# A change to a kernel

A Trainium2 kernel in raw Bass. Each change is traced through the code before it is run; then its result is given, and at the end why.

## The inputs

From the reference program:

~~~python
kernel_name = 'mk_flamingo_gated_d2_seqx_r4_3c956f'
~~~

The reference program's inputs, by name, type and shape:

~~~text
x: float32 [4, 512, 512]
ctx_1024: float32 [4, 512, 256]
g_xattn: float32 [2]
g_ffn: float32 [2]
L0_xattn_in_proj_w: float32 [512, 256]
L0_xattn_conv_w: float32 [512, 4]
L0_xattn_conv_b: float32 [512]
L0_xattn_x_proj_w: float32 [48, 512]
L0_xattn_dt_proj_w: float32 [512, 16]
L0_xattn_dt_proj_b: float32 [512]
L0_xattn_A_log: float32 [512, 16]
L0_xattn_D: float32 [512]
L0_ffn_gate_w: float32 [2048, 512]
L0_ffn_gate_b: float32 [2048]
L0_ffn_val_w: float32 [2048, 512]
L0_ffn_val_b: float32 [2048]
L0_ffn_out_w: float32 [512, 2048]
L0_ffn_out_b: float32 [512]
L1_xattn_Wq: float32 [512, 2048]
L1_xattn_Wk: float32 [256, 2048]
L1_xattn_Wv: float32 [256, 2048]
L1_xattn_Wo: float32 [2048, 512]
L1_xattn_gq: float32 [128]
L1_xattn_gk: float32 [128]
L1_ffn_gate_up_proj: float32 [4, 512, 1024]
L1_ffn_down_proj: float32 [4, 512, 512]
~~~

## The kernel

This version passes the check below. Parts that the changes do not touch are left out, as marked.

~~~python
import concourse.bass as bass
from concourse import mybir
from contextlib import ExitStack
F32 = mybir.dt.float32
BF16 = mybir.dt.bfloat16
ALU = mybir.AluOpType
ACT = mybir.ActivationFunctionType
AXX = mybir.AxisListType.X
VE = bass.BassVectorEngine
AE = bass.BassScalarEngine
TE = bass.BassTensorEngine
GE = bass.BassGpSimd
NB, L, DX, DC = 4, 512, 512, 256
NS, DR = 16, 16
HID = 2048
NH, HD = 16, 128
GH = 2
NG = NH // GH
GW = GH * HD
NE, IE = 4, 512
MAGIC = 12582912.0
EPS = 1e-5
NDMA = 140
UW = 18560
# ... lines 25 to 30 left out
        self.ap, self.free = ap, []
class Ring:
    def __init__(self, aps):
        self.slots, self.n = [Slot(a) for a in aps], 0
    def take(self):
        s = self.slots[self.n % len(self.slots)]
        self.n += 1
        free, s.free = s.free, []
        return s, free
class Program:
# ... lines 41 to 50 left out
    def pe(self, f, *args, deps=(), **kw):
        return self.put("pe", f, args, kw, deps)
    def dve(self, f, *args, deps=(), **kw):
        return self.put("dve", f, args, kw, deps)
    def act(self, f, *args, deps=(), **kw):
        return self.put("act", f, args, kw, deps)
    def pool(self, f, *args, deps=(), **kw):
        return self.put("pool", f, args, kw, deps)
    def dma(self, dst, src, deps=(), eng="sp"):
        n = len(self.dmas)
        deps = list(deps)
        if n >= NDMA:
            deps.append(self.dmas[n - NDMA])
        h = self.put(eng, "dma", (dst, src), {}, deps)
        h.sig = True
        h.sem, h.val = n % NDMA, 16 * (n // NDMA + 1)
        self.dmas.append(h)
        return h
    def last(self, *engs):
        return [self.q[e][-1][0] for e in engs if self.q[e]]
# ... lines 71 to 77 left out
    def emit(self, eng, e, esem, dsem):
        seen = {}
        for h, f, args, kw, deps in self.q[eng]:
            need = {}
            for d in deps:
                key = d.eng if d.sem is None else d.sem
# ... lines 84 to 94 left out
def flamingo(nc, A, out):
    ctx = ExitStack()
    with ctx:
        def sb(name, shape, dt=F32):
            return ctx.enter_context(nc.sbuf_tensor("s_" + name, shape, dt))
        P = Program()
# ... lines 101 to 115 stand in the diff
        xpw = sb("xpw", [128, 4, 48])
        dtw = sb("dtw", [16, DX])
        wqg = sb("wqg", [128, 4, HID], BF16)
        wqv = sb("wqv", [128, 4, HID], BF16)
# ... lines 120 to 126 stand in the diff
        dl = sb("dl", [128, 4, L])
        du = sb("du", [128, 4, L])
        M = sb("M", [128, 5120])
        xd = M[0:48, 4200:4712]
        bcs = [sb(f"bc{i}", [128, 2, L]) for i in range(2)]
        st = sb("st", [128, 64])
        U = sb("U", [128, UW])
        banks = [ctx.enter_context(nc.psum_tensor(f"p_{i}", [128, 512], F32)) for i in range(8)]
        ring = first = Ring(banks[4:8])
        Y = Ring(banks[0:4]).slots
# ... lines 137 to 144 left out
        h1 = pool(GE.memset, identf[:], 0.0)
        h1 = pool(GE.affine_select, out=identf[:], in_=identf[:], compare_op=ALU.not_equal, fill=1.0, base=0,
                  pattern=[[-1, 128]], channel_multiplier=1, deps=[h1])
        h_id = pool(GE.tensor_copy, identb[:], identf[:], deps=[h1])
        def load_batch(b, deps=()):
            hx = dma(xr[b % 2][:], A["x"][b].rearrange("(t p) d -> p t d", p=128), deps)
            hc = dma(cT[b % 2][:], A["ctxT"][b].rearrange("(t p) l -> p t l", p=128), deps)
            return hx, hc
        h_ip = dma(ipw[:], A["ipwT"].rearrange("(t p) e -> p t e", p=128))
        loaded = {0: load_batch(0)}
# ... lines 155 to 159 left out
        h_ob = dma(obt[:], A["out_b"].partition_broadcast(128))
# ... lines 161 to 163 left out
        h_ob = dve(VE.tensor_scalar, obt[:], obt[:], gts[:, 2:3], None, ALU.mult, deps=[h_ob, h_th])
        h_gqk = dve(VE.tensor_tensor, gqk[:, 0:1], gqk[:, 0:1], gqk[:, 1:2], ALU.mult, deps=[h_gq, h_gk])
        h_gqk = dve(VE.tensor_scalar, gqk[:, 0:1], gqk[:, 0:1], HD ** -0.5, None, ALU.mult, deps=[h_gqk])
        def rowstat(src, dst, h, tmp):
            a = dve(VE.bn_stats, tmp[:, 0:6], src, deps=h)
            a = dve(VE.bn_aggr, dst, tmp[:, 0:6], deps=[a])
            a = dve(VE.tensor_scalar, dst[:, 1:2], dst[:, 1:2], EPS, None, ALU.add, deps=[a])
            return pool(GE.tensor_tensor, dst[:, 1:2], dst[:, 1:2], mhalf[:, 0:1], ALU.pow, deps=[a, hm])
        def quantize():
# ... lines 173 to 178 stand in the diff
                v = A[name].rearrange("(t p) h -> p t h", p=128)
                hs = []
                for c in range(4):
                    dst = stg[(4 * w + c) % NST]
                    fr = loads[4 * w + c - NST][1] if 4 * w + c >= NST else []
# ... lines 184 to 188 left out
                    ha = act(AE.activation, junk, dst, ACT.Abs, accum_out=wab[:, 4 * w + c:4 * w + c + 1],
                             deps=[hl, ha])
                    hs.append(ha)
                    yield
                hr = dve(VE.tensor_reduce, wab[:, 12 + w:13 + w], wab[:, 4 * w:4 * w + 4], AXX, ALU.add, deps=hs)
                s, fr = ring.take()
                hp = pe(TE.matmul, s.ap[:, 0:1], onesf, wab[:, 12 + w:13 + w], start=True, stop=True,
                        deps=[h01, hr, *fr])
# ... lines 197 to 202 stand in the diff
                for c in range(4):
                    src = stg[(4 * w + c) % NST]
                    if w < 2:
                        dst = (wqg, wqv)[w][:, c, :]
                    else:
                        dst = wqo[:, 4 * c:4 * c + 4, :].rearrange("p t h -> p (t h)")
                    hb = dve(VE.tensor_scalar, dst, src, thr[:, 2 * w + 1:2 * w + 2], None, ALU.is_lt, deps=[ht])
                    hq = dve(VE.scalar_tensor_tensor, dst, src, thr[:, 2 * w:2 * w + 1], dst, ALU.is_gt,
                             ALU.subtract, deps=[hb])
# ... lines 212 to 217 stand in the diff
            hx, hc = loaded[b]
            x, c = xr[b % 2], cT[b % 2]
            xs = M[:, 0:2060].rearrange("p (t l) -> p t l", t=4)
# ... lines 221 to 227 stand in the diff
                s, fr = ring.take()
                for k in range(2):
                    hp = pe(TE.matmul, s.ap[:, :], ipw[:, k, t * 128:(t + 1) * 128], c[:, k, :], start=(k == 0),
                            stop=(k == 1), deps=[h_ip, hc, *fr])
                ha = act(AE.copy, xs[:, t, 3:515], s.ap[:, :], deps=[hp, *old])
# ... lines 233 to 281 left out
            for n in range(NS):
                bs, fr = bring.take()
                hb = [dma(bs.ap[:, i, :], bcd[b, i * NS + n].partition_broadcast(128), [hbc, *fr]) for i in range(2)]
                for g in range(2):
# ... lines 286 to 298 left out
                    h2 = dve(VE.tensor_tensor_scan, hs, a.ap, w.ap, 0.0, ALU.mult, ALU.add, deps=[h1, hmul, *he])
                    a.free.append(h2)
                    yield
                    hmul = dve(VE.tensor_tensor, wv, hs.rearrange("p (t l) -> p t l", t=2), rep(bs.ap[:, 1, :], 2),
                               ALU.mult, deps=[h2, hb[1]])
                    if b:
                        yv = u[:, 2 * g:2 * g + 2, :]
                        hy = dve(VE.tensor_tensor, yv, yv, wv, ALU.add, deps=[hmul, *hys])
                        hys = [*hys[-3:], hy]
                    else:
                        for t in range(2):
                            hy = pe(TE.matmul, Y[2 * g + t].ap[:, :], identf[:], wv[:, t, :], start=(n == 0),
                                    stop=(n == NS - 1), deps=[hmul, h_id])
# ... lines 312 to 318 stand in the diff
                hn = dve(VE.tensor_scalar, M1[:, t, :], x[:, t, :], st[:, 8 * t:8 * t + 1], st[:, 8 * t + 1:8 * t + 2],
                         ALU.subtract, ALU.mult, deps=[hst, *old])
                hzs.append(act(AE.activation, M1[:, t, :], M1[:, t, :], ACT.Silu, deps=[hn]))
            yield
# ... lines 323 to 335 left out
            for lt in range(4):
                s, fr = ring.take()
                for t in range(4):
                    hp = pe(TE.transpose, s.ap[:, t * 128:(t + 1) * 128], M0[:, t, lt * 128:(lt + 1) * 128], identf[:],
                            deps=[*hys, h_id, *fr])
                h1 = dve(VE.scalar_tensor_tensor, x[:, lt, :], s.ap[:, :], gts[:, 0:1], x[:, lt, :], ALU.mult, ALU.add,
# ... lines 342 to 348 stand in the diff
            (U[:, o:o + 1024], 4), (U[:, o + 1024:o + 1536], 2), (U[:, o + 1536:o + 2048], 2),
            (U[:, o + 2048:o + 3072], GH))) for o in (15488, 12288)])
        wv = {n: A[n].rearrange("(k p) n -> p k n", p=128) for n in ("Wq", "Wk", "Wv", "Wo")}
        pend = {}
        def fetch(b, g, deps):
            w, fr = wr.take()
            cs = slice(g * GW, (g + 1) * GW)
            deps = [*deps, *fr]
            hw = [dma(w.ap[1], wv["Wk"][:, :, cs], deps), dma(w.ap[2], wv["Wv"][:, :, cs], deps),
                  dma(w.ap[0], wv["Wq"][:, :, cs], deps), dma(w.ap[3], wv["Wo"][:, g * GH:(g + 1) * GH, :], deps)]
            pend[b, g] = (w, (hw[2], hw[0], hw[1], hw[3]))
        def quant(src, amax, dst, tmp, sc, dep, mul):
            a = dve(VE.tensor_scalar, sc[:, 0:1], amax, mul, EPS, ALU.mult, ALU.max, deps=dep)
            a = dve(VE.reciprocal, sc[:, 1:2], sc[:, 0:1], deps=[a])
            a = dve(VE.tensor_scalar, sc[:, 1:2], sc[:, 1:2], 127.0 * mul, None, ALU.mult, deps=[a])
# ... lines 364 to 432 stand in the diff
                    sv = s.ap[:, 0:256].bitcast(BF16)
                    for k in range(4):
                        hp = pe(TE.transpose, sv[:, k * 128:(k + 1) * 128],
                                hqs.ap[:, (4 * k4 + k) * 128:(4 * k4 + k + 1) * 128], identb[:], deps=[hq, *fr])
                    hc = act(AE.copy, ht_.ap[:, 4 * k4:4 * k4 + 4, :].rearrange("p k t -> p (k t)"), sv,
# ... lines 438 to 499 stand in the diff
            hn = dve(VE.tensor_scalar, tp.ap, x[:, t, :], q[:, 8 * t:8 * t + 1], q[:, 8 * t + 1:8 * t + 2],
                     ALU.subtract, ALU.mult, deps=[hst, *frt, *old])
            def turn():
                s, fr = ring.take()
                for k in range(4):
                    hp = pe(TE.transpose, s.ap[:, k * 128:(k + 1) * 128], tp.ap[:, k * 128:(k + 1) * 128], identf[:],
                            deps=[hn, h_id, *fr])
                tp.free.append(hp)
                hc = act(AE.copy, xT[:, :, t * 128:(t + 1) * 128],
                         s.ap[:, :].rearrange("p (k t) -> p k t", k=4), deps=[hp, *old])
                s.free.append(hc)
                return hc
            return turn
        nr = Ring([U[:, i * GW:(i + 1) * GW] for i in range(4)])
        sqr = Ring([U[:, 1024 + i * 512:1536 + i * 512] for i in range(GH)])
        kT = U[:, 2048:3072].rearrange("p (h t) -> p h t", h=GH)
        V = U[:, 3072:4096].rearrange("p (t n) -> p t n", t=4)
        axT = U[:, 4096:6144].rearrange("p (k t) -> p k t", k=4)
        OT = U[:, 6144:7168].rearrange("p (h t) -> p h t", h=GH)
        Pm = U[:, 7168:9216].rearrange("p (t n) -> p t n", t=4)
        PT = U[:, 9216:11264].rearrange("p (t n) -> p t n", t=4)
# ... lines 521 to 531 stand in the diff
                    for k in range(4):
                        hp = pe(TE.matmul, s.ap[:, :], w.ap[0][:, k, hd * 128:(hd + 1) * 128], axT[:, k, :],
                                start=(k == 0), stop=(k == 3), deps=[*S["hxT"], hw[0], *fr])
                    sq, frs = sqr.take()
                    h1 = act(AE.activation, sq.ap, s.ap[:, :], ACT.Square, deps=[hp, *frs, *S["old"]])
# ... lines 537 to 542 stand in the diff
                s, fr = ring.take()
                for hd in range(GH):
                    sq, h1 = S["sq"][hd]
                    for t in range(4):
                        hp = pe(TE.matmul, s.ap[:, 4 * hd + t:4 * hd + t + 1], sq.ap[:, t * 128:(t + 1) * 128],
                                ones[:], start=True, stop=True, deps=[h1, h0, *fr])
                    sq.free.append(hp)
                S["sq"] = []
                h1 = dve(VE.tensor_scalar, rq, s.ap[:, 0:4 * GH], 1.0 / HD, EPS, ALU.mult, ALU.add,
# ... lines 552 to 558 stand in the diff
                        hp = pe(TE.matmul, s.ap[:, 0:GW], c[:, k, t * 128:(t + 1) * 128], w.ap[1][:, k, :],
                                start=(k == 0), stop=(k == 1), deps=[hcx, hw[1], *fr])
                    nm, frn = nr.take()
                    h1 = act(AE.activation, nm.ap, s.ap[:, 0:GW], ACT.Square, deps=[hp, *frn, *S["old"]])
                    qs = aq[:, 32 + GH * t:32 + GH * t + GH]
                    h2 = dve(VE.tensor_reduce, qs, nm.ap.rearrange("p (h d) -> p h d", h=GH), AXX, ALU.add,
                             deps=[h1, *S["old"]])
                    h3 = dve(VE.tensor_scalar, qs, qs, 1.0 / HD, EPS, ALU.mult, ALU.add, deps=[h2])
                    h4 = pool(GE.tensor_tensor, qs, qs, mhalf[:, 0:GH], ALU.pow, deps=[h3, hm])
                    h5 = dve(VE.tensor_tensor, nm.ap.rearrange("p (h d) -> p h d", h=GH),
                             s.ap[:, 0:GW].rearrange("p (h d) -> p h d", h=GH),
                             qs.unsqueeze(2).to_broadcast([128, GH, HD]), ALU.mult, deps=[h4])
                    s.free.append(h5)
                    S["nk"].append((nm, h5))
                    if t % 2:
                        yield 1
            def turn_k():
# ... lines 576 to 583 stand in the diff
                             deps=[hp, h_gqk, *S["kq"], *S["old"]])
# ... lines 585 to 591 stand in the diff
                        hp = pe(TE.matmul, s.ap[:, 0:GW], c[:, k, t * 128:(t + 1) * 128], w.ap[2][:, k, :],
                                start=(k == 0), stop=(k == 1), deps=[hcx, hw[2], *fr])
                    hc = act(AE.copy, V[:, t, :], s.ap[:, 0:GW], deps=[hp, *S["pv"], *S["old"]])
                    s.free.append(hc)
                    S["hv"].append(hc)
                    if t % 2:
                        yield 1
            def scores(hd):
                mx, sm, rc = (aq[:, 64 + 16 * hd + 4 * i:68 + 16 * hd + 4 * i] for i in range(3))
                out_ = []
                for t in range(4):
# ... lines 603 to 609 left out
                    h2 = act(AE.activation, Pm[:, t, :], s.ap[:, :], ACT.Exp, bias=mx[:, t:t + 1], scale=rqt,
                             accum_out=sm[:, t:t + 1], deps=[h1, *S["pm"], *S["old"]])
                    s.free.append(h2)
                    h3 = dve(VE.reciprocal, rc[:, t:t + 1], sm[:, t:t + 1], deps=[h2])
# ... lines 614 to 617 left out
                S["rq"] = [h2]
                S["lasts"] = hp
            def turn_p():
                S["hpt"] = []
# ... lines 622 to 629 stand in the diff
                    if kt % 2:
                        yield 1
                S["pm"] = [hp]
            def mix(hd):
                s, fr = ring.take()
                for kt in range(4):
                    hp = pe(TE.matmul, s.ap[:, :], V[:, kt, hd * 128:(hd + 1) * 128], PT[:, kt, :],
                            start=(kt == 0), stop=(kt == 3), deps=[S["hpt"][kt], *S["hv"], *fr])
                S["pt"] = [hp]
                hc = act(AE.copy, OT[:, hd, :], s.ap[:, :], deps=[hp, *S["ot"], *S["old"]])
# ... lines 640 to 646 stand in the diff
                        hp = pe(TE.matmul, s.ap[:, :], OT[:, hd, t * 128:(t + 1) * 128], w.ap[3][:, hd, :],
                                start=(hd == 0), stop=(hd == GH - 1), deps=[*ho, hw[3], *fr])
                    h_x[b][t] = dve(VE.scalar_tensor_tensor, x[:, t, :], s.ap[:, :], gts[:, 1:2], x[:, t, :], ALU.mult,
                                    ALU.add, deps=[hp, h_x[b][t], h_th, *S["hxT"]])
                    s.free.append(h_x[b][t])
                    if t % 2:
# ... lines 653 to 707 stand in the diff
                S["pv"] = [mix(1)]
# ... lines 709 to 724 stand in the diff
                        wqo[:, 8 * i:8 * i + 8, :].bitcast(F32).rearrange("p k n -> p (k n)").rearrange(
                            "p (k n) -> p k n", k=4)) for i, w1 in enumerate((wqg, wqv))])
            old_w = P.last("pe")
            x3v = x3d.rearrange("(t j e) d -> e t j d", e=NE, j=128)
# ... lines 729 to 737 left out
            tmp = Ring([M[:, 1024 + i * 512:1536 + i * 512] for i in range(4)])
            state = {}
            def rows(e, bs):
                if e not in state:
                    state[e] = [*xq_.take(), *xTr.take(), [], []]
                    if e < 2:
                        state[e][1] = [*state[e][1], *h_x3[NB - 2 + e]]
                xs, fr, xt, frx, turns, hT = state[e]
                hx = fetch_x(e, xs, fr, bs)
                turns += [layer_T(xs.ap, hx[i], xt.ap, tmp, st, frx, b) for i, b in enumerate(bs)]
# ... lines 748 to 757 left out
        def moe(rows, turn, state, fetch_w, ws):
# ... lines 759 to 764 left out
            for e in range(NE):
# ... lines 766 to 790 left out
                for b in range(NB):
# ... lines 792 to 795 left out
                    h1 = dve(VE.scalar_tensor_tensor, x[:, b, :], s.ap[:, :], gts[:, 3:4], x[:, b, :], ALU.mult, ALU.add,
                             deps=[hp, *hT, h_th])
                    s.free.append(h1)
                    xs.free.append(dma(ov[e, :, b, :], x[:, b, :], [h1]))
                it_read = [hp]
# ... lines 801 to 832 stand in the diff
        block = ctx.enter_context(nc.Block())
        @block.tensor
        def _(e):
            P.emit("pe", e, esem, dsem)
        @block.vector
        def _(e):
            P.emit("dve", e, esem, dsem)
        @block.scalar
        def _(e):
            P.emit("act", e, esem, dsem)
        @block.gpsimd
        def _(e):
            P.emit("pool", e, esem, dsem)
        @block.sync
        def _(e):
            P.emit("sp", e, esem, dsem)
            for d in P.dmas[-NDMA:]:
                e.wait_ge(dsem[d.sem], d.val)
def kernel(**inputs):
    import numpy as np
    import concourse.bacc as bacc
# ... lines 854 to 862 stand in the diff
        "x": i["x"], "ctxT": i["ctx_1024"].transpose(0, 2, 1), "g_xattn": i["g_xattn"], "g_ffn": i["g_ffn"],
        "ipwT": i["L0_xattn_in_proj_w"].T,
        "xpwT": i["L0_xattn_x_proj_w"].T, "dtwT": i["L0_xattn_dt_proj_w"].T,
        "gateT": i["L0_ffn_gate_w"].T, "gate_b": i["L0_ffn_gate_b"], "valT": i["L0_ffn_val_w"].T,
# ... lines 867 to 880 left out
~~~

## The check

Each version is built for the chip and then run in the instruction-level simulator with its race detector on. The run must end, and the outputs must be finite and agree with the reference within bounds. A version can fail by a data race, a semaphore race, a deadlock, NaN or inf, wrong values, a read of memory that it has not written, or a refusal by the build. The simulator fills memory that was never written with NaN and refuses most reads of bytes that still belong to an earlier tile.

## Change 1, to the kernel above

~~~diff
--- before.py
+++ after.py
@@ -101,15 +101,17 @@
         pe, dve, act, pool, dma = P.pe, P.dve, P.act, P.pool, P.dma
         bcd = nc.dram_tensor("bc_scratch", [NB, 2 * NS, L], F32, kind="Internal").ap()
         x3d = nc.dram_tensor("x3_scratch", [NB * L, DX], F32, kind="Internal").ap()
+        brd = nc.dram_tensor("bias_scratch", [128, 1024], BF16, kind="Internal").ap()
         identf = sb("identf", [128, 128])
         identb = sb("identb", [128, 128], BF16)
         ones = sb("ones", [128, 1])
         fq = sb("fq", [128, 128])
         mhalf = sb("mhalf", [128, 16])
-        small = sb("small", [128, 94])
+        small = sb("small", [128, 97])
         Aneg = small[:, 0:64].rearrange("p (t n) -> p t n", t=4)
         cw = small[:, 64:80].rearrange("p (t k) -> p t k", t=4)
         cb, dtb, Dv, gqk = small[:, 80:84], small[:, 84:88], small[:, 88:92], small[:, 92:94]
+        pick = small[:, 94:97]
         gts = sb("gts", [128, 4])
         obt = sb("obt", [128, DX])
         ipw = sb("ipw", [128, 2, DX])
@@ -120,7 +122,7 @@
         wqo = sb("wqo", [128, 16, DX], BF16)
         wab = sb("wab", [128, 16])
         gam = sb("gam", [128, 3])
-        thr = sb("thr", [128, 6])
+        thr = sb("thr", [128, 8])
         xr = [sb(f"x{i}", [128, 4, DX]) for i in range(2)]
         cT = [sb(f"cT{i}", [128, 2, L]) for i in range(2)]
         u = sb("u", [128, 4, L])
@@ -173,6 +175,14 @@
             NST = 7
             stg = [U[:, i * 2048:(i + 1) * 2048] for i in range(NST)]
             junk = U[:, NST * 2048:(NST + 1) * 2048]
+            raw = U[:, 16512:17536]
+            rows, part = (U[:, o:o + 512].bitcast(BF16) for o in (17536, 18048))
+            hz = pool(GE.memset, raw, 0.0)
+            h_raw = []
+            for ch in range(4):
+                for i, name in enumerate(("gate_b", "val_b")):
+                    h_raw.append(dma(raw[32 * ch:32 * ch + 9, 512 * i:512 * i + 512],
+                                     A[name][512 * ch:512 * ch + 512].partition_broadcast(9), [hz]))
             ha = None
             loads, tot = [], []
             for w, name in enumerate(("gateT", "valT", "outT")):
@@ -197,6 +207,10 @@
                 hg = dve(VE.tensor_scalar, gam[:, w:w + 1], s.ap[:, 0:1], 1.0 / (DX * HID), EPS, ALU.mult, ALU.max,
                          deps=[hp])
                 s.free.append(hg)
+                if w < 2:
+                    hgs = dve(VE.reciprocal, thr[:, 6 + w:7 + w], gam[:, w:w + 1], deps=[hg])
+                    hbr = dve(VE.tensor_scalar, raw[:, 512 * w:512 * w + 512], raw[:, 512 * w:512 * w + 512],
+                              thr[:, 6 + w:7 + w], None, ALU.mult, deps=[hgs, *h_raw])
                 ht = dve(VE.tensor_scalar, thr[:, 2 * w:2 * w + 1], gam[:, w:w + 1], 0.5, None, ALU.mult, deps=[hg])
                 ht = dve(VE.tensor_scalar, thr[:, 2 * w + 1:2 * w + 2], gam[:, w:w + 1], -0.5, None, ALU.mult,
                          deps=[hg])
@@ -212,6 +226,19 @@
                     loads[4 * w + c][1].append(hq)
                     tot.append(hq)
                     yield
+                if w == 1:
+                    h1 = act(AE.copy, part, raw, deps=[hbr])
+                    yield
+                    h2 = dve(VE.tensor_scalar, rows, part, pick[:, 0:1], None, ALU.mult, deps=[h1, h_gq])
+                    h3 = dve(VE.tensor_tensor, raw, raw, part, ALU.subtract, deps=[h1])
+                    h1 = act(AE.copy, part, raw, deps=[h3, h2])
+                    yield
+                    h2 = dve(VE.scalar_tensor_tensor, rows, part, pick[:, 1:2], rows, ALU.mult, ALU.add,
+                             deps=[h1, h2])
+                    h3 = dve(VE.tensor_tensor, raw, raw, part, ALU.subtract, deps=[h1, h3])
+                    h2 = dve(VE.scalar_tensor_tensor, rows, raw, pick[:, 2:3], rows, ALU.mult, ALU.add,
+                             deps=[h2, h3])
+                    quantize.rows = dma(brd, rows, [h2])
             quantize.done = tot
         h_x = {}
         def mamba(b):
@@ -221,7 +248,7 @@
             ac = M[:, 2060:4108].rearrange("p (t l) -> p t l", t=4)
             M0 = M[:, 0:2048].rearrange("p (t l) -> p t l", t=4)
             M1 = M[:, 2048:4096].rearrange("p (t l) -> p t l", t=4)
-            old = P.last("dve", "act", "pe")
+            old = [fdone[b - 1]] if b else []
             hz = dve(VE.memset, xs[:, :, 0:3], 0.0, deps=old)
             hacc = []
             for t in range(4):
@@ -312,7 +339,7 @@
                     w.free.append(hy)
                     yield
                 bs.free += [hmul, h1]
-            old = P.last("dve", "act", "pe", "pool")
+            old = [hmul, hy]
             hzs = []
             for t in range(4):
                 hst = rowstat(x[:, t, :], st[:, 8 * t:8 * t + 2], [hx, *old], st[:, 8 * t + 2:8 * t + 8])
@@ -342,7 +369,10 @@
                          deps=[hp, h_th, *hzs])
                 s.free.append(h1)
                 h_x[b].append(h1)
-            yield
+                if lt % 2:
+                    yield
+            mdone[b] = h1
+        mdone, fdone = {}, {}
         bring = Ring([t[:] for t in bcs])
         fstate = {}
         wr = Ring([tuple(v.rearrange("p (k n) -> p k n", k=k) for v, k in (
@@ -364,69 +394,73 @@
             a = dve(VE.tensor_scalar, tmp, src, sc[:, 1:2], MAGIC, ALU.mult, ALU.add, deps=[a])
             return dve(VE.tensor_scalar, dst, tmp, MAGIC, 127.0, ALU.subtract, ALU.min,
                        deps=[a, *dep])
-        def ffn_in(b):
-            x = xr[b % 2]
-            xq, q = U[:, 1024:1536], fq
-            xqb = Ring([U[:, o:o + 256].bitcast(BF16) for o in (0, 1792)])
-            xT = [U[:, o:o + 256].bitcast(BF16).rearrange("p (k t) -> p k t", k=4) for o in (256, 512, 768, 1536)]
-            old = P.last("pe", "act")
-            hn_, hx_, sc_, hq_ = [], [], [], []
-            for t in range(4):
+        def flat(t):
+            return t[:, :, :].rearrange("p t l -> p (t l)")
+        fq_ring = Ring([M[:, o:o + 320].bitcast(BF16) for o in (3840, 4672)])
+        xTs = [M[:, 2048 + 320 * t:2368 + 320 * t].bitcast(BF16).rearrange("p (k t) -> p k t", k=5) for t in range(4)]
+        brow = M[:, 4160:4672].bitcast(BF16)
+        fxq = M[:, 3328:3840]
+        tr_ = Ring([M[:, 1024:1536], M[:, 1536:2048]])
+        hbr_ = Ring([flat(dl), flat(u)])
+        hqb_ = Ring([flat(du)[:, 0:1024].bitcast(BF16)])
+        hT_ = Ring([v.bitcast(BF16).rearrange("p (k t) -> p k t", k=16) for v in (flat(du)[:, 1024:2048], M[:, 0:1024])])
+        def ffn(b):
+            x, q = xr[b % 2], fq
+            old = [mdone[b]]
+            hrow = dma(brow, brd, [quantize.rows, *old])
+            hzz = [pool(GE.memset, s.ap[:, 512:640], 0.0, deps=old) for s in fq_ring.slots]
+            def enter(t):
                 xt = x[:, t, :]
                 qt = q[:, 32 * t:32 * t + 32]
                 hst = rowstat(xt, qt[:, 0:2], [h_x[b][t], *old], qt[:, 2:8])
-                hn = dve(VE.tensor_scalar, xq, xt, qt[:, 0:1], qt[:, 1:2], ALU.subtract, ALU.mult,
-                         deps=[hst, *hq_, *old])
-                ha = dve(VE.tensor_reduce, qt[:, 8:9], xq, AXX, ALU.max, apply_absolute_value=True, deps=[hn])
-                xb_, frb = xqb.take()
-                hq_ = [hq] = [quant(xq, qt[:, 8:9], xb_.ap, xq, qt[:, 10:12], [ha, *frb], 1.0)]
-                hs1 = dve(VE.tensor_scalar, qt[:, 12:13], qt[:, 10:11], gam[:, 0:1], 1.0 / 127.0, ALU.mult, ALU.mult,
-                          deps=[hq])
-                hs2 = dve(VE.tensor_scalar, qt[:, 13:14], qt[:, 10:11], gam[:, 1:2], 1.0 / 127.0, ALU.mult, ALU.mult,
-                          deps=[hq])
+                hn = dve(VE.tensor_scalar, fxq, xt, qt[:, 0:1], qt[:, 1:2], ALU.subtract, ALU.mult, deps=[hst, *old])
+                ho = pool(GE.tensor_tensor, xt, xt, obt[:], ALU.add, deps=[hn, h_ob])
+                yield
+                ha = dve(VE.tensor_reduce, qt[:, 8:9], fxq, AXX, ALU.max, apply_absolute_value=True, deps=[hn])
+                xb, frb = fq_ring.take()
+                hq = quant(fxq, qt[:, 8:9], xb.ap[:, 0:512], fxq, qt[:, 10:12], [ha, *frb], 1.0)
+                z = xb.ap[:, 512:640].rearrange("p (c r) -> p c r", c=4)
+                part, hp = qt[:, 11:12], hq
+                for i in range(3):
+                    hc = pool(GE.tensor_copy, z[:, :, 3 * i:3 * i + 3], part.unsqueeze(2).to_broadcast([128, 4, 3]),
+                              deps=[hp, *hzz, *frb])
+                    if i < 2:
+                        hp = pool(GE.tensor_tensor, qt[:, 22 + i:23 + i], part, z[:, 0, 3 * i:3 * i + 1], ALU.subtract,
+                                  deps=[hc])
+                        part = qt[:, 22 + i:23 + i]
+                h1 = dve(VE.tensor_scalar, qt[:, 12:13], qt[:, 10:11], gam[:, 0:1], 0.5 / 127.0, ALU.mult, ALU.mult,
+                         deps=[hq])
+                h2 = dve(VE.tensor_scalar, qt[:, 13:14], qt[:, 10:11], gam[:, 1:2], 2.0 / 127.0, ALU.mult, ALU.mult,
+                         deps=[hq])
+                h2 = dve(VE.tensor_tensor, qt[:, 13:14], qt[:, 13:14], qt[:, 12:13], ALU.mult, deps=[h1, h2])
+                yield
                 s, fr = ring.take()
-                sv = s.ap[:, 0:256].bitcast(BF16)
-                for k in range(4):
-                    hp = pe(TE.transpose, sv[:, k * 128:(k + 1) * 128], xb_.ap[:, k * 128:(k + 1) * 128], identb[:],
-                            deps=[hq, h_id, *fr])
-                xb_.free.append(hp)
-                hx_.append(act(AE.copy, xT[t].rearrange("p k t -> p (k t)"), sv, deps=[hp, *old]))
-                s.free.append(hx_[-1])
-                hn_.append(hn)
-                sc_.append((hs1, hs2))
+                sv = s.ap[:, 0:320].bitcast(BF16)
+                for k in range(5):
+                    hp = pe(TE.transpose, sv[:, k * 128:(k + 1) * 128], xb.ap[:, k * 128:(k + 1) * 128], identb[:],
+                            deps=[hq, hc, h_id, *fr])
+                xb.free.append(hp)
+                hx = act(AE.copy, xTs[t].rearrange("p k t -> p (k t)"), sv, deps=[hp, *old])
+                s.free.append(hx)
+                ready.append((hx, h1, h2, ho))
                 yield
-            fstate[b] = (hn_, hx_, sc_)
-        def ffn(b):
-            x, q = xr[b % 2], fq
-            xT = [U[:, o:o + 256].bitcast(BF16).rearrange("p (k t) -> p k t", k=4) for o in (256, 512, 768, 1536)]
-            gb, vb = U[:, 2048:4096], U[:, 13312:15360]
-            g1r, tr, v1r = (Ring([U[:, o + i:o + i + 512] for i in (0, 512)]) for o in (4096, 5120, 6144))
-            hbr = Ring([U[:, o:o + 2048] for o in (7168, 9216)])
-            hqb = Ring([U[:, 11264:12288].bitcast(BF16)])
-            hT = Ring([U[:, 12288:13312].bitcast(BF16).rearrange("p (k t) -> p k t", k=16)])
-            hn_, hx_, sc_ = fstate.pop(b)
-            old = P.last("dve", "act", "pe", "pool")
-            h_gb, h_vb = [], []
-            for ch in range(4):
-                cs = slice(ch * 512, (ch + 1) * 512)
-                h_gb.append(dma(gb[:, cs], A["gate_b"][cs].partition_broadcast(128), old))
-                h_vb.append(dma(vb[:, cs], A["val_b"][cs].partition_broadcast(128), old))
-            fetch(b, 0, P.last("pe"))
             def quant_hidden(t, hslot, hhs):
                 qt = q[:, 32 * t:32 * t + 32]
                 h = hslot.ap
                 ha = dve(VE.tensor_reduce, qt[:, 16:17], h, AXX, ALU.max, apply_absolute_value=True, deps=hhs)
-                hqs, frq = hqb.take()
+                hqs, frq = hqb_.take()
                 hq = quant(h, qt[:, 16:17], hqs.ap, h, qt[:, 18:20], [ha, *frq], 0.5)
                 hslot.free.append(hq)
                 hs3 = dve(VE.tensor_scalar, qt[:, 20:21], qt[:, 18:19], gam[:, 2:3], 1.0 / 127.0, ALU.mult, ALU.mult,
                           deps=[hq])
                 hs3 = dve(VE.tensor_scalar, qt[:, 20:21], qt[:, 20:21], gts[:, 2:3], None, ALU.mult, deps=[hs3, h_th])
-                return t, hqs, hq, hs3
-            def finish(t, hqs, hq, hs3):
+                return hqs, hq, hs3
+            def leave(t, hslot, hhs):
                 xt = x[:, t, :]
                 qt = q[:, 32 * t:32 * t + 32]
-                ht_, frt = hT.take()
+                hqs, hq, hs3 = quant_hidden(t, hslot, hhs)
+                yield
+                ht_, frt = hT_.take()
                 hev = []
                 for k4 in range(4):
                     s, fr = ring.take()
@@ -438,62 +472,73 @@
                              deps=[hp, *frt, *old])
                     s.free.append(hc)
                     hev.append(hc)
+                    if k4 % 2:
+                        yield
                 hqs.free.append(hp)
-                yield
                 s, fr = ring.take()
                 for k in range(16):
                     hp = pe(TE.matmul, s.ap[:, :], ht_.ap[:, k, :], wqo[:, k, :], start=(k == 0), stop=(k == 15),
                             deps=[*hev, *fr])
                 ht_.free.append(hp)
-                h1 = dve(VE.scalar_tensor_tensor, xt, s.ap[:, :], qt[:, 20:21], xt, ALU.mult, ALU.add,
-                         deps=[hp, hs3, hn_[t]])
-                s.free.append(h1)
-                h_x[b][t] = dve(VE.tensor_tensor, xt, xt, obt[:], ALU.add, deps=[h1, h_ob])
-            ready = None
-            for t in range(4):
+                yield
+                h_x[b][t] = fdone[b] = dve(VE.scalar_tensor_tensor, xt, s.ap[:, :], qt[:, 20:21], xt, ALU.mult, ALU.add,
+                                           deps=[hp, hs3, ready[t][3]])
+                s.free.append(h_x[b][t])
+            def middle(t):
                 qt = q[:, 32 * t:32 * t + 32]
-                hslot, frh = hbr.take()
+                hx, hs1, hs2, _ = ready[t]
+                hslot, frh = hbr_.take()
                 h = hslot.ap
                 hhs = []
-                tail = finish(*ready) if ready else iter(())
+                def product(ch, w, o):
+                    cs = slice(ch * 512, (ch + 1) * 512)
+                    s, fr = ring.take()
+                    for k in range(4):
+                        pe(TE.matmul, s.ap[:, :], xTs[t][:, k, :], w[:, k, cs], start=(k == 0), stop=False,
+                           deps=[hx, *quantize.done, *fr])
+                    r = slice(32 * ch, 32 * ch + 9)
+                    return s, pe(TE.matmul, s.ap[:, :], xTs[t][r, 4, :], brow[r, o:o + 512], start=False, stop=True,
+                                 deps=[hrow])
                 for ch in range(4):
-                    cs = slice(ch * 512, (ch + 1) * 512)
-                    s, fr = ring.take()
-                    for k in range(4):
-                        hp = pe(TE.matmul, s.ap[:, :], xT[t][:, k, :], wqg[:, k, cs], start=(k == 0), stop=(k == 3),
-                                deps=[hx_[t], *quantize.done, *fr])
-                    g1, frg = g1r.take()
-                    h1 = dve(VE.scalar_tensor_tensor, g1.ap, s.ap[:, :], qt[:, 12:13], gb[:, cs], ALU.mult, ALU.add,
-                             deps=[hp, sc_[t][0], h_gb[ch], *frg, *old])
-                    s.free.append(h1)
-                    tt, frt = tr.take()
-                    h2 = act(AE.activation, tt.ap, g1.ap, ACT.Tanh, scale=0.5, deps=[h1, *frt])
-                    yield
-                    s, fr = ring.take()
-                    for k in range(4):
-                        hp = pe(TE.matmul, s.ap[:, :], xT[t][:, k, :], wqv[:, k, cs], start=(k == 0), stop=(k == 3),
-                                deps=[hx_[t], *fr])
-                    v1, frv = v1r.take()
-                    h4 = dve(VE.scalar_tensor_tensor, v1.ap, s.ap[:, :], qt[:, 13:14], vb[:, cs], ALU.mult, ALU.add,
-                             deps=[hp, sc_[t][1], h_vb[ch], *frv, *old])
-                    s.free.append(h4)
-                    h3 = dve(VE.scalar_tensor_tensor, tt.ap, tt.ap, 1.0, g1.ap, ALU.add, ALU.mult, deps=[h2])
-                    g1.free.append(h3)
-                    h5 = pool(GE.tensor_tensor, h[:, cs], tt.ap, v1.ap, ALU.mult, deps=[h3, h4, *frh, *old])
+                    s, hp = product(ch, wqg, 0)
+                    tt, frt = tr_.take()
+                    h2 = act(AE.activation, tt.ap, s.ap[:, :], ACT.Tanh, scale=qt[:, 12:13],
+                             deps=[hp, hs1, *frt, *old])
+                    yield
+                    s2, hp2 = product(ch, wqv, 512)
+                    h3 = dve(VE.scalar_tensor_tensor, tt.ap, tt.ap, 1.0, s.ap[:, :], ALU.add, ALU.mult, deps=[h2, hp])
+                    s.free.append(h3)
+                    yield
+                    h5 = dve(VE.scalar_tensor_tensor, h[:, ch * 512:(ch + 1) * 512], s2.ap[:, :], qt[:, 13:14], tt.ap,
+                             ALU.mult, ALU.mult, deps=[hp2, h3, hs2, *frh, *old])
+                    s2.free.append(h5)
                     tt.free.append(h5)
-                    v1.free.append(h5)
                     hhs.append(h5)
-                    if ch:
-                        next(tail, None)
-                    yield
-                ready = quant_hidden(t, hslot, hhs)
-            yield from attn_head(b)
-            tail = finish(*ready)
-            next(tail)
-            yield
-            attn_turn(b)
-            next(tail, None)
-            yield
+                return hslot, hhs
+            ready = []
+            yield from enter(0)
+            last = None
+            for t in range(4):
+                nxt = enter(t + 1) if t < 3 else iter(())
+                mid = middle(t)
+                n = 0
+                while True:
+                    try:
+                        next(mid)
+                    except StopIteration as done:
+                        hid = done.value
+                        break
+                    yield
+                    n += 1
+                    if n in (2, 4, 6):
+                        next(nxt, None)
+                    if last and n % 2:
+                        next(last, None)
+                for other in (nxt, last or iter(())):
+                    for _ in other:
+                        yield
+                last = leave(t, *hid)
+            yield from last
         def layer_T(x, hx, xT, tmp, q, old, t):
             hst = rowstat(x[:, t, :], q[:, 8 * t:8 * t + 2], [hx, *old], q[:, 8 * t + 2:8 * t + 8])
             tp, frt = tmp.take()
@@ -521,11 +566,11 @@
         qT = U[:, 11264:12288].rearrange("p (h t) -> p h t", h=GH)
         aq = U[:, 15360:15488]
         rq = aq[:, 48:48 + 4 * GH]
-        astate = {}
-        def attn_parts(b):
-            x, c, hcx = xr[b % 2], cT[b % 2], loaded[b][1]
-            S = {"kq": [], "hq": [], "hk": [], "hv": [], "sq": [], "nk": [], "rq": [], "pm": [], "pt": [], "pv": [],
+        def attn_parts():
+            S = {"axr": [], "kq": [], "hq": [], "hk": [], "hv": [], "sq": [], "nk": [], "rq": [], "pm": [], "pt": [], "pv": [],
                  "ot": [], "ho": [], "hrq": None, "old": [], "hxT": []}
+            def rows(b):
+                return [layer_T(xr[b % 2], h_x[b][t], axT, sqr, aq, [*S["axr"], *S["old"]], t) for t in range(4)]
             def proj_q(w, hw):
                 for hd in range(GH):
                     s, fr = ring.take()
@@ -537,6 +582,7 @@
                     hc = act(AE.copy, qT[:, hd, :], s.ap[:, :], deps=[hp, *S["kq"], *S["old"]])
                     s.free += [h1, hc]
                     S["hq"].append(hc)
+                    S["axr"] = [hp]
                     S["sq"].append((sq, h1))
                     yield 1
             def norm_q():
@@ -552,7 +598,8 @@
                          deps=[hp, *S["rq"], *S["old"]])
                 s.free.append(h1)
                 S["hrq"] = pool(GE.tensor_tensor, rq, rq, mhalf[:, 0:4 * GH], ALU.pow, deps=[h1, hm])
-            def proj_k(w, hw):
+            def proj_k(b, w, hw):
+                c, hcx = cT[b % 2], loaded[b][1]
                 for t in range(4):
                     s, fr = ring.take()
                     for k in range(2):
@@ -576,8 +623,7 @@
                 for t, (nm, h5) in enumerate(S["nk"]):
                     s, fr = ring.take()
                     for hd in range(GH):
-                        hp = pe(TE.transpose, s.ap[:, hd * 128:(hd + 1) * 128], nm.ap[:, hd * 128:(hd + 1) * 128],
-                                identf[:], deps=[h5, h_id, *fr])
+                        hp = pe(TE.transpose, s.ap[:, hd * 128:(hd + 1) * 128], nm.ap[:, hd * 128:(hd + 1) * 128], identf[:], deps=[h5, h_id, *fr])
                     nm.free.append(hp)
                     hc = act(AE.activation, kT[:, :, t * 128:(t + 1) * 128],
                              s.ap[:, 0:GW].rearrange("p (h t) -> p h t", h=GH), ACT.Copy, scale=gqk[:, 0:1],
@@ -585,7 +631,8 @@
                     s.free.append(hc)
                     S["hk"].append(hc)
                 S["nk"] = []
-            def proj_v(w, hw):
+            def proj_v(b, w, hw):
+                c, hcx = cT[b % 2], loaded[b][1]
                 for t in range(4):
                     s, fr = ring.take()
                     for k in range(2):
@@ -622,8 +669,7 @@
                 for kt in range(4):
                     s, fr = ring.take()
                     for t in range(4):
-                        hp = pe(TE.transpose, s.ap[:, t * 128:(t + 1) * 128], Pm[:, t, kt * 128:(kt + 1) * 128],
-                                identf[:], deps=[*S["hpn"], *fr])
+                        hp = pe(TE.transpose, s.ap[:, t * 128:(t + 1) * 128], Pm[:, t, kt * 128:(kt + 1) * 128], identf[:], deps=[*S["hpn"], *fr])
                     hc = act(AE.copy, PT[:, kt, :], s.ap[:, :], deps=[hp, *S["pt"], *S["old"]])
                     s.free.append(hc)
                     S["hpt"].append(hc)
@@ -640,7 +686,8 @@
                 s.free.append(hc)
                 S["ho"].append(hc)
                 return hp
-            def project(w, hw, ho):
+            def project(b, w, hw, ho):
+                x = xr[b % 2]
                 for t in range(4):
                     s, fr = ring.take()
                     for hd in range(GH):
@@ -653,55 +700,52 @@
                         yield 1
                 S["ot"] = [hp]
                 w.free.append(hp)
-            return S, proj_q, norm_q, proj_k, turn_k, proj_v, scores, turn_p, mix, project
-        def attn_head(b):
-            parts = attn_parts(b)
-            S, proj_q, norm_q, proj_k, turn_k, proj_v, *_ = parts
-            S["old"] = old = P.last("pe", "dve", "pool")
-            tmp = Ring([Pm[:, i, :] for i in range(4)])
-            w, hw = pend.pop((b, 0))
-            turns = [layer_T(xr[b % 2], h_x[b][t], axT, tmp, aq, old, t) for t in range(2)]
-            yield from proj_k(w, hw)
-            yield from proj_v(w, hw)
-            astate[b] = (parts, w, hw, turns, tmp, old)
-        def attn_turn(b):
-            parts, w, hw, turns, tmp, old = astate[b]
-            S = parts[0]
-            turns.append(layer_T(xr[b % 2], h_x[b][2], axT, tmp, aq, old, 2))
+            return S, rows, proj_q, norm_q, proj_k, turn_k, proj_v, scores, turn_p, mix, project
+        def attn():
+            S, rows, proj_q, norm_q, proj_k, turn_k, proj_v, scores, turn_p, mix, project = attn_parts()
+            S["old"] = P.last("dve", "act", "pe", "pool")
+            groups = [(b, g) for b in range(NB) for g in range(NG)]
+            fetch(0, 0, S["old"])
+            fetch(0, 1, S["old"])
+            w, hw = pend.pop((0, 0))
+            yield from proj_k(0, w, hw)
+            yield from proj_v(0, w, hw)
+            turn_k()
+            yield None
+            turns = rows(0)
             for f in turns:
                 S["hxT"].append(f())
-            parts[4]()
-        def attn(b):
-            parts, w, hw, turns, tmp, old = astate.pop(b)
-            S, proj_q, norm_q, proj_k, turn_k, proj_v, scores, turn_p, mix, project = parts
-            fetch(b, 1, P.last("pe", "dve"))
-            f = layer_T(xr[b % 2], h_x[b][3], axT, tmp, aq, old, 3)
-            S["old"] = P.last("dve", "act", "pe", "pool")
-            yield
-            S["hxT"].append(f())
             yield from proj_q(w, hw)
             norm_q()
-            yield
             late = None
-            for g in range(NG):
+            begin(1)
+            for n, (b, g) in enumerate(groups):
+                nxt = groups[n + 1] if n + 1 < len(groups) else None
                 yield from scores(0)
                 if late:
                     yield from project(*late)
-                    if g + 1 < NG:
-                        fetch(b, g + 1, [])
+                    if g == 0:
+                        h_x3[b - 1] = [dma(x3d[(b - 1) * L + t * 128:(b - 1) * L + (t + 1) * 128, :],
+                                           xr[(b - 1) % 2][:, t, :], [h_x[b - 1][t]]) for t in range(4)]
+                        begin(b + 1)
+                    if nxt:
+                        fetch(*nxt, [])
                 yield from turn_p()
                 mix(0)
                 yield from scores(1)
-                here = (w, hw)
-                if g + 1 < NG:
+                here = (b, w, hw)
+                if nxt:
                     S["kq"] = [S["lasts"]]
                     S["hq"], S["hk"] = [], []
-                    w, hw = pend.pop((b, g + 1))
-                    yield from proj_k(w, hw)
+                    w, hw = pend.pop(nxt)
+                    if nxt[0] != b:
+                        yield None
+                        turns = rows(nxt[0])
+                    yield from proj_k(nxt[0], w, hw)
+                    if nxt[0] != b:
+                        S["hxT"] = [f() for f in turns]
+                        yield 1
                     yield from proj_q(w, hw)
-                elif b + 1 < NB:
-                    yield None
-                    yield from ffn_in(b + 1)
                 else:
                     yield from tail[0][3]()
                 yield from turn_p()
@@ -709,16 +753,15 @@
                 late = (*here, S["ho"])
                 S["ho"] = []
                 yield 1
-                if g + 1 < NG:
+                if nxt:
                     norm_q()
                     S["hv"] = []
-                    yield from proj_v(w, hw)
+                    yield from proj_v(nxt[0], w, hw)
                     turn_k()
                     yield 1
             yield from project(*late)
-            h_x3[b] = [dma(x3d[b * L + t * 128:b * L + (t + 1) * 128, :], x_t(b)[:, t, :], [h_x[b][t]]) for t in range(4)]
-        def x_t(b):
-            return xr[b % 2]
+            h_x3[b] = [dma(x3d[b * L + t * 128:b * L + (t + 1) * 128, :], xr[b % 2][:, t, :], [h_x[b][t]])
+                       for t in range(4)]
         h_x3 = {}
         def moe_setup():
             wr = Ring([(w1[:, :, :].bitcast(F32).rearrange("p k n -> p (k n)").rearrange("p (k n) -> p k n", k=4),
@@ -801,32 +844,37 @@
                 w.free.append(hp)
                 if e + 2 < NE:
                     ws[e + 2] = fetch_w(e + 2)
-        def weave(main, side, rate):
+        side = []
+        def begin(b):
+            if b < NB:
+                loaded[b] = load_batch(b, [*h_x3[b - 2], *P.last("pe")] if b > 1 else [])
+                side.append(layer0(b))
+            else:
+                f = moe_setup()
+                tail.append((*f[:5], {0: f[0](0), 1: f[0](1)}))
+        def layer0(b):
+            yield from mamba(b)
+            yield from ffn(b)
+        def weave(main, rate):
             credit = 0.0
             for step in main:
-                credit = 1e9 if step is None else credit + rate * (step or 0)
-                while credit >= 1 and next(side, 0) != 0:
+                credit = 1e9 if step is None else credit + rate * step
+                while side and credit >= 1:
+                    if next(side[0], 0) == 0:
+                        side.pop(0)
                     credit -= 1
-            for _ in side:
+                if not side:
+                    credit = 0.0
+        tail = []
+        side.append(quantize())
+        weave((1 for _ in mamba(0)), 0.5)
+        for s in side:
+            for _ in s:
                 pass
-        def layers(b):
-            for _ in ffn(b):
-                yield 0.3
-            if b == NB - 1:
-                f = moe_setup()
-                tail.append((f[0], f[1], f[2], f[3], f[4], {0: f[0](0), 1: f[0](1)}))
-            for step in attn(b):
-                yield step
-        tail = []
-        weave((1 for _ in mamba(0)), quantize(), 0.5)
+        side[:] = [ffn(0)]
         ring = Ring([])
         ring.slots = Y + first.slots
-        for _ in ffn_in(0):
-            pass
-        for b in range(NB):
-            if b + 1 < NB:
-                loaded[b + 1] = load_batch(b + 1, h_x3[b - 1] + P.last("pe") if b else [])
-            weave(layers(b), mamba(b + 1) if b + 1 < NB else iter(()), 0.55)
+        weave(attn(), 0.95)
         fetch_w, rows, turn, _, state, ws = tail[0]
         moe(rows, turn, state, fetch_w, ws)
         P.number()
@@ -854,9 +902,11 @@
     from concourse.bass_utils import run_bass_kernel_spmd as run
     i = {k: np.asarray(v) for k, v in inputs.items()}
     cols = lambda a: np.asarray(a).reshape(4, 128, -1).transpose(1, 0, 2).reshape(128, -1)
+    r = np.arange(128) % 32
+    pick = np.stack([(r < 9) & (r % 3 == j) for j in range(3)], axis=1).astype(np.float32)
     small = np.concatenate([
         cols(i["L0_xattn_A_log"]), cols(i["L0_xattn_conv_w"]), cols(i["L0_xattn_conv_b"]),
-        cols(i["L0_xattn_dt_proj_b"]), cols(i["L0_xattn_D"]), i["L1_xattn_gq"][:, None], i["L1_xattn_gk"][:, None],
+        cols(i["L0_xattn_dt_proj_b"]), cols(i["L0_xattn_D"]), i["L1_xattn_gq"][:, None], i["L1_xattn_gk"][:, None], pick,
     ], axis=1)
     host = {
         "small": small,
~~~

### Trace

**Step 1. Hunks in order.**
- Allocation: adds `brd` in DRAM, `pick = small[:, 94:97]`, and `thr` with 8 columns.
- `quantize`: adds `raw = U[:, 16512:17536]`, `rows` at U 17536:18048, `part` at U 18048:18560, eight bias loads, a bf16 split, and `quantize.rows = dma(brd, rows, [h2])`.
- `mamba`: `old` becomes `fdone[b - 1]` or nothing, then `[hmul, hy]`; `mdone` is set.
- `ffn`: moves from U into M, dl, u and du. Biases enter by a K=9 matmul. `enter`, `middle` and `leave` are generators.
- Attention: one generator over all 32 groups, with `S["old"]` taken once and `fetch(0, 0)` and `fetch(0, 1)` at its start.
- Driver: `begin`, `layer0`, a `side` list, rate 0.95.
- Host: builds `pick`.

**Step 2. New bytes in quantize.** The staging slots end at 14336 and `junk` ends at 16384. `raw`, `rows` and `part` end at 18560, which equals `UW`. `small` and `thr` grow by 20 bytes per partition. `raw` is fully set by `hz` before the DMAs fill nine partitions per quadrant, so the split reads no unwritten bytes. `hbr` waits on `*h_raw`; the second ACT copy waits `[h3, h2]`. The vector chain is closed by those handles.

**Step 3. Does the bias algebra hold?** Column block 4 of `xb` is 4 by 32, and `z[:, :, 3*i:3*i+3]` puts scale part i in columns 3i to 3i+2. After the transpose, partition 32c+r holds scale part r//3. `pick` keeps bias part r%3 on that row. The nine products sum to (127/amax)(bias/gam). Multiplying by amax·gam/127 returns the bias. `qt12` carries 0.5 for tanh, and `qt13` becomes 2·0.5 times both scales. The hidden value is unchanged.

**Step 4. Is the K=9 matmul legal?** Both operands start at partition 32·ch, so 0, 32, 64 or 96. The Trainium skill's tensor engine page allows row tiles at those starts. The output covers 128 partitions of the bank already being accumulated, with `start=False`. The five transposes fill 640 bf16, or 1280 bytes of one bank.

**Step 5. M reuse.** Does `brow` at 4160:4672 collide with `xd` at 4200:4712? `hrow` waits on `mdone[b]`, the final DVE add of mamba, which waits on the transposes of the finished result. The next mamba waits on `fdone[b]`, behind the last output matmul of `ffn`. Part of mamba is left out, but its printed data chain starts at copies that carry `old`. The scan results reach M1's rewrite through `hmul` and `hy`.

**Step 6. The single `old` of attention.** `weave(attn(), 0.95)` runs `S["old"] = P.last("dve", "act", "pe", "pool")` before `ffn(0)` emits anything. The list has no `sp` entry. The fetch slots are `for o in (15488, 12288)`, so slot 0 covers U 15488:18560. Its parts are Wq 15488:16512, Wk 16512:17024, Wv 17024:17536 and Wo 17536:18560. Wk and Wv overwrite `raw`, whose readers are DVE and ACT instructions; those are in `old`. Wo overwrites `rows` and `part`.

**Step 7. Who still reads `rows`?** `quantize.rows = dma(brd, rows, [h2])` reads U 17536:18048 on the DMA side. The Wo fetch writes `w.ap[3]` with `deps = [*deps, *fr]`, and the first `fr` is empty. Is the store's completion in that set by another path? Of the printed waits, only `hrow = dma(brow, brd, [quantize.rows, *old])` names it, and that is emitted in `ffn(0)` after both fetches. No compute engine waited on the store earlier: the following w=2 work uses staging slots and `thr`. `quantize.done = tot` lists DVE handles only.

**Step 8. Does the DMA slot rule close it?** `if n >= NDMA: deps.append(self.dmas[n - NDMA])` adds a wait only on the DMA 140 places earlier. Printed DMAs before the fetch: 12 weight loads, 8 bias loads, 1 store, 32 broadcasts, a few batch loads, and some in left-out lines. That is about 75, so index n - 140 does not arise. Both transfers default to `eng="sp"`, so they are issued in order. The Trainium skill's DMA page says nothing orders DMAs across the sixteen engines; its guarantee that earlier reads have finished is only within one queue of one engine. The store reads 128 partitions of 2 KiB and Wo writes 128 partitions of 4 KiB. No wait on the store's own semaphore separates this write after read. In time the store likely ended during the w=2 weights.

**Step 9. PSUM holds across yields.** `middle` takes bank s at one yield and appends `s.free` only after the next `product` has taken s2. The eight-slot ring returns s on the eighth later take. One side step apart, attention takes up to 4 (`turn_k`) and `leave` up to 2, so s2 is the seventh at worst. At rate 0.95, one main step in about twenty passes without a side step. Then `proj_v` plus `turn_k` make 6 takes, and with 2 from `leave` the eighth take falls on s with an empty `fr`. Whether that alignment is met depends on yields in left-out lines, so it remains possible, not certain.

**Step 10. Remaining places.** `begin(b + 1)` reloads `xr` behind `h_x3[b-1]` and the last PE work. `yield None` drains `side` before `rows` of the next batch. `ready[t]` exists because `enter(t + 1)` is drained before the next `middle`. The MoE scratch in M follows `fdone[3]` on the DVE queue.

**Step 11. Weighing.** The strongest suspect is the pair of the bias-row store reading U 17536:18048 and the first Wo fetch writing it; no printed wait on the store's own semaphore comes before the fetch. The PSUM hold is a second, schedule-dependent race. The values otherwise work out. The forecast is a data race at the first fetch, with some doubt over whether same-queue DMA issue is treated as ordering.

Verdict before the run: it fails with a data race (chance of passing: 32 in 100).

### Result

The version failed with a data race.

~~~text
RaceCondition: Single-core race (core 0)
WRITE(s_U) without proper synchronization with prior op READ(s_U) which is PE instruction #432, but this WRITE is only synchronized with PE instructions through #431.
Prior Instruction I-578 :  PE Matmult wait:S[e_dve]>=301 out=[dt.float32@p_4_set:[[512, 128], [1, 128]]] in=[dt.float32@s_identf_set:[[128, 128], [1, 128]], dt.float32@s_U_set+1024:[[18560, 128], [1, 128]]] start_tensor_calc=True stop_tensor_calc=True is_transpose=True tile_size=(128, 128) tile_position=(0, 0) 
Current Instruction I-6981 : DVE TensorScalarPtr wait:S[e_pool]>=80 out=[dt.float32@s_U_set+1024:[[18560, 128], [1, 512]]] in=[dt.float32@s_x0_set+1024:[[2048, 128], [1, 512]], dt.float32@s_U_set+15376:[[18560, 128], [1, 1]], dt.float32@s_U_set+15377:[[18560, 128], [1, 1]]] op0=AluOpType.subtract reverse0=False op1=AluOpType.mult reverse1=False apply_transpose=False is_tensor_scalar_addr=False is_scalar_tensor_tensor=False is_tensor_tensor_scan=False negate_second_output=False  update:S[e_dve]++1
~~~

## Trying a fix

The message's write is layer_T's hn for t=2: it reads s_x0+1024 with the scalars at U 15376 and 15377, and fills U 1024:1536, slot 0 of sqr. The read, PE #432, is turn 0's first transpose of that slot. The new rows(b) calls layer_T four times in a list before any f() runs. sqr has only GH = 2 slots, and tp.free.append(hp) stands in turn(), so the takes for t=2 and t=3 return empty frt and reuse live tiles. The change set this off by replacing the four-slot Pm ring. A repair must emit each turn before its slot is taken again. Pm is still in use at a batch change, so making rows lazy is safer than enlarging the ring; it mends both callers, since each runs f() before drawing the next item.

~~~diff
--- before.py
+++ after.py
@@ -571,5 +571,5 @@
                  "ot": [], "ho": [], "hrq": None, "old": [], "hxT": []}
             def rows(b):
-                return [layer_T(xr[b % 2], h_x[b][t], axT, sqr, aq, [*S["axr"], *S["old"]], t) for t in range(4)]
+                return (layer_T(xr[b % 2], h_x[b][t], axT, sqr, aq, [*S["axr"], *S["old"]], t) for t in range(4))
             def proj_q(w, hw):
                 for hd in range(GH):
~~~

Each tile is now normalised and its transposes recorded before the next take, so t=2 and t=3 wait on the transposes of t=0 and t=1. At a batch change the norms move behind proj_k, while side is empty and axr and h_x stay fixed. No bytes are added. The run stopped before any later ffn met a full attention group, so the PSUM hold of step 9 may still show. Chance of passing: 57 in 100.

The patched version passed the check.

The pass confirms that recording each turn before the next take closes the race; it was not run on a chip. The patch cures the fault. It gives up normalising all four tiles ahead of `proj_k` at a batch change, and of the turns at the start. Neither caller was tested alone. Another place to check is the first Wo fetch of steps 6 to 8, which still carries no handle of `quantize.rows`.

## Why change 1 failed

The deciding rule comes from the code: a slot's next writer waits only for the handles already in `free` when `take` is called. A release that a deferred call records later protects nothing until that call has run.

Before the change, `Ring([Pm[:, i, :] for i in range(4)])` gave each of the four tiles its own slot, so the late release did no harm.

A chip could be harmed too: engines synchronise only through semaphores, so tiles 2 and 3 can overwrite 0 and 1 before PE reads them.

The trace in hindsight. Right forecast by a wrong cause: steps 6 to 8 decided it with the bias-row store against the first Wo fetch, a pair the message does not name. The trace never tested `sqr`'s two slots against four takes.

Step 11 is false. "The values otherwise work out": tiles 2 and 3 may overwrite tiles 0 and 1 before transposition. "a data race at the first fetch": the report is a DVE write at U 1024 in `layer_T`.

The patched version keeps the store and fetch lines and passes, so the checker does not object there; the chip's order stays unsettled. It also keeps step 9's late `s.free` and all the yields of change 1, and its run met no conflict. Step 9 rested on left-out yields, and step 8's "about 75" was a guess.

To carry over. When a helper takes a ring slot at once but records the release in a deferred call, check, for every take that comes back to a slot of the ring now passed in, that the deferred call of that slot's earlier tile has already run.
